# Raw Bass kernel for a four-layer pre-norm GNN: sorted-edge windowed segment sums, indirect gathers, and a pipelined message MLP with a node MLP epilogue

A Trainium2 kernel in raw Bass, reviewed for correctness before it was run.

## The reference

~~~python
import numpy as np
import jax
import jax.numpy as jnp
def _softmax(x, axis=-1):
    return jax.nn.softmax(x, axis=axis)
def _gelu(x):
    return jax.nn.gelu(x, approximate=True)
def _silu(x):
    return jax.nn.silu(x)
def _sigmoid(x):
    return jax.nn.sigmoid(x)
def _layernorm(x, axis=-1, eps=1e-05):
    m = jnp.mean(x, axis=axis, keepdims=True)
    v = jnp.var(x, axis=axis, keepdims=True)
    return (x - m) / jnp.sqrt(v + eps)
def _scatter_add(tgt, idx, src, axis=0):
    return tgt.at[idx].add(src)
def _segment_sum(src, seg, n):
    return jax.ops.segment_sum(src, seg, n)
kernel_name = 'mk_gnn_preln_d4_gnn_r32_cd4fd2'
def setup_inputs(seed: int=0):
    np.random.seed(seed)
    _w = jnp.asarray
    def _rec_inputs():
        import jax
        import jax.numpy as jnp
        _gk = jax.random.key(seed)
        x = -8.49e-07 + 0.004471 * jax.random.normal(jax.random.fold_in(_gk, 1), (3125, 64), jnp.float32)
        _s = jax.random.randint(jax.random.fold_in(_gk, 2), (25000,), 0, 3125, jnp.int32)
        _d = jax.random.randint(jax.random.fold_in(_gk, 3), (25000,), 0, 3125, jnp.int32)
        _loop = jnp.arange(3125, dtype=jnp.int32)
        src = jnp.concatenate([_s, _d, _loop])
        dst = jnp.concatenate([_d, _s, _loop])
        _o = jnp.argsort(dst, stable=True)
        src = src[_o]
        dst = dst[_o]
        edge_attr_64 = -8.16379e-05 + 0.999858 * jax.random.normal(jax.random.fold_in(_gk, 12), (53125, 64), jnp.float32)
        edge_weight = jax.random.uniform(jax.random.fold_in(_gk, 14), (53125,), jnp.float32, 0.0, 0.999998)
        return (x, src, dst, edge_attr_64, edge_weight)
    x, src, dst, edge_attr_64, edge_weight = _rec_inputs()
    def _L0_gnn_setup():
        import jax, jax.numpy as jnp
        import numpy as np
        NUM_NODES = 3125
        EMB_DIM = 64
        N_LAYERS = 3
        N_EDGES = 37500
        key = jax.random.key(seed)
        k_emb, k_edge = jax.random.split(key)
        limit = float(np.sqrt(6.0 / (NUM_NODES + EMB_DIM)))
        emb = jax.random.uniform(k_emb, (NUM_NODES, EMB_DIM), jnp.float32, -limit, limit)
        edge_index = jax.random.randint(k_edge, (2, N_EDGES), 0, NUM_NODES, dtype=jnp.int64)
        return {'emb': emb, 'edge_index': edge_index}
    _L0_gnn_all = _L0_gnn_setup()
    _L0_gnn_in = {k: v for k, v in _L0_gnn_all.items() if k in ()}
    del _L0_gnn_all
    def _L1_gnn_setup():
        import jax, jax.numpy as jnp
        import numpy as np
        N_NODES = 50000
        N_EDGES = 25000
        D_IN = 64
        D_OUT = 64
        def _gcn_conv(x, edge_index, edge_weight, W, b):
            n = x.shape[0]
            loop = jnp.arange(n, dtype=edge_index.dtype)
            row = jnp.concatenate([edge_index[0], loop])
            col = jnp.concatenate([edge_index[1], loop])
            w = jnp.concatenate([edge_weight, jnp.ones((n,), dtype=edge_weight.dtype)])
            deg = jax.ops.segment_sum(w, col, num_segments=n)
            dinv = jnp.where(deg > 0, jax.lax.rsqrt(jnp.where(deg > 0, deg, 1.0)), 0.0)
            norm = dinv[row] * w * dinv[col]
            h = x @ W
            msg = h[row] * norm[:, None]
            out = jax.ops.segment_sum(msg, col, num_segments=n)
            return out + b
        key = jax.random.key(seed)
        k1, k2, k3, k4 = jax.random.split(key, 4)
        ins = jax.random.normal(k1, (N_NODES, D_IN), dtype=jnp.float32)
        edge_index = jax.random.randint(k2, (2, N_EDGES), 0, N_NODES, dtype=jnp.int64)
        edge_attr = jax.random.uniform(k3, (N_EDGES,), dtype=jnp.float32)
        W = jax.random.normal(k4, (D_IN, D_OUT), dtype=jnp.float32) * (1.0 / np.sqrt(D_IN))
        b = jnp.zeros((D_OUT,), dtype=jnp.float32)
        return {'ins': ins, 'edge_index': edge_index, 'edge_attr': edge_attr, 'W': W, 'b': b}
    _L1_gnn_all = _L1_gnn_setup()
    _L1_gnn_in = {k: v for k, v in _L1_gnn_all.items() if k in ('W', 'b')}
    del _L1_gnn_all
    def _L2_gnn_setup():
        import jax, jax.numpy as jnp
        import numpy as np
        N_NODES = 3125
        N_EDGES = 50000
        D_IN = 64
        D_OUT = 64
        key = jax.random.key(seed)
        k1, k2, k3, k4, k5 = jax.random.split(key, 5)
        feat = jax.random.normal(k1, (N_NODES, D_IN), dtype=jnp.float32)
        W_self = jax.random.normal(k2, (D_OUT, D_IN), dtype=jnp.float32) * (1.0 / np.sqrt(D_IN))
        W_neigh = jax.random.normal(k3, (D_OUT, D_IN), dtype=jnp.float32) * (1.0 / np.sqrt(D_IN))
        src = jax.random.randint(k4, (N_EDGES,), 0, N_NODES, dtype=jnp.int32)
        dst = jax.random.randint(k5, (N_EDGES,), 0, N_NODES, dtype=jnp.int32)
        return {'feat': feat, 'W_self': W_self, 'W_neigh': W_neigh, 'src': src, 'dst': dst}
    _L2_gnn_all = _L2_gnn_setup()
    _L2_gnn_in = {k: v for k, v in _L2_gnn_all.items() if k in ('W_self', 'W_neigh')}
    del _L2_gnn_all
    def _L3_gnn_setup():
        import jax, jax.numpy as jnp
        import numpy as np
        N, D = (3125, 64)
        E, DE = (50000, 64)
        MSG_H, MSG_OUT = (128, 64)
        NODE_H = 128
        LN_EPS = 1e-05
        key = jax.random.key(seed)
        ks = jax.random.split(key, 10)
        def glorot(k, shape):
            fan_in = shape[0]
            return jax.random.normal(k, shape, jnp.float32) / jnp.sqrt(jnp.float32(fan_in))
        return {'nodes': jax.random.normal(ks[0], (N, D), jnp.float32), 'edges': jax.random.normal(ks[1], (E, DE), jnp.float32), 'senders': jax.random.randint(ks[2], (E,), 0, N, jnp.int32), 'receivers': jax.random.randint(ks[3], (E,), 0, N, jnp.int32), 'msg_W1': glorot(ks[4], (2 * D + DE, MSG_H)), 'msg_b1': jnp.zeros((MSG_H,), jnp.float32), 'msg_W2': glorot(ks[5], (MSG_H, MSG_OUT)), 'msg_b2': jnp.zeros((MSG_OUT,), jnp.float32), 'node_W1': glorot(ks[6], (D + MSG_OUT, NODE_H)), 'node_b1': jnp.zeros((NODE_H,), jnp.float32), 'node_W2': glorot(ks[7], (NODE_H, D)), 'node_b2': jnp.zeros((D,), jnp.float32), 'ln_scale': jnp.ones((D,), jnp.float32), 'ln_offset': jnp.zeros((D,), jnp.float32)}
    _L3_gnn_all = _L3_gnn_setup()
    _L3_gnn_in = {k: v for k, v in _L3_gnn_all.items() if k in ('msg_W1', 'msg_b1', 'msg_W2', 'msg_b2', 'node_W1', 'node_b1', 'node_W2', 'node_b2', 'ln_scale', 'ln_offset')}
    del _L3_gnn_all
    return {'x': x, 'src': src, 'dst': dst, 'edge_attr_64': edge_attr_64, 'edge_weight': edge_weight, 'L1_gnn_W': _L1_gnn_in['W'], 'L1_gnn_b': _L1_gnn_in['b'], 'L2_gnn_W_self': _L2_gnn_in['W_self'], 'L2_gnn_W_neigh': _L2_gnn_in['W_neigh'], 'L3_gnn_msg_W1': _L3_gnn_in['msg_W1'], 'L3_gnn_msg_b1': _L3_gnn_in['msg_b1'], 'L3_gnn_msg_W2': _L3_gnn_in['msg_W2'], 'L3_gnn_msg_b2': _L3_gnn_in['msg_b2'], 'L3_gnn_node_W1': _L3_gnn_in['node_W1'], 'L3_gnn_node_b1': _L3_gnn_in['node_b1'], 'L3_gnn_node_W2': _L3_gnn_in['node_W2'], 'L3_gnn_node_b2': _L3_gnn_in['node_b2'], 'L3_gnn_ln_scale': _L3_gnn_in['ln_scale'], 'L3_gnn_ln_offset': _L3_gnn_in['ln_offset']}
def reference(x, src, dst, edge_attr_64, edge_weight, L1_gnn_W, L1_gnn_b, L2_gnn_W_self, L2_gnn_W_neigh, L3_gnn_msg_W1, L3_gnn_msg_b1, L3_gnn_msg_W2, L3_gnn_msg_b2, L3_gnn_node_W1, L3_gnn_node_b1, L3_gnn_node_W2, L3_gnn_node_b2, L3_gnn_ln_scale, L3_gnn_ln_offset):
    import jax
    import jax.numpy as jnp
    def _L0_gnn_ref(emb, edge_index):
        import jax, jax.numpy as jnp
        import numpy as np
        NUM_NODES = 3125
        EMB_DIM = 64
        N_LAYERS = 3
        N_EDGES = 37500
        row, col = (edge_index[0], edge_index[1])
        num_nodes = emb.shape[0]
        ones = jnp.ones(row.shape[0], dtype=emb.dtype)
        deg = jax.ops.segment_sum(ones, col, num_segments=num_nodes)
        deg_inv_sqrt = jnp.where(deg > 0, jax.lax.rsqrt(jnp.maximum(deg, 1.0)), 0.0)
        norm = deg_inv_sqrt[row] * deg_inv_sqrt[col]
        def lgconv(x):
            msgs = x[row] * norm[:, None]
            return jax.ops.segment_sum(msgs, col, num_segments=num_nodes)
        x = emb
        acc = x
        for _ in range(N_LAYERS):
            x = lgconv(x)
            acc = acc + x
        return acc / (N_LAYERS + 1)
    def _L1_gnn_ref(ins, edge_index, edge_attr, W, b):
        import jax, jax.numpy as jnp
        import numpy as np
        N_NODES = 50000
        N_EDGES = 25000
        D_IN = 64
        D_OUT = 64
        def _gcn_conv(x, edge_index, edge_weight, W, b):
            n = x.shape[0]
            loop = jnp.arange(n, dtype=edge_index.dtype)
            row = jnp.concatenate([edge_index[0], loop])
            col = jnp.concatenate([edge_index[1], loop])
            w = jnp.concatenate([edge_weight, jnp.ones((n,), dtype=edge_weight.dtype)])
            deg = jax.ops.segment_sum(w, col, num_segments=n)
            dinv = jnp.where(deg > 0, jax.lax.rsqrt(jnp.where(deg > 0, deg, 1.0)), 0.0)
            norm = dinv[row] * w * dinv[col]
            h = x @ W
            msg = h[row] * norm[:, None]
            out = jax.ops.segment_sum(msg, col, num_segments=n)
            return out + b
        x = _gcn_conv(ins, edge_index, edge_attr, W, b)
        return jax.nn.relu(x)
    def _L2_gnn_ref(feat, W_self, W_neigh, src, dst):
        import jax, jax.numpy as jnp
        import numpy as np
        N_NODES = 3125
        N_EDGES = 50000
        D_IN = 64
        D_OUT = 64
        n = feat.shape[0]
        msgs = feat[src]
        summed = jax.ops.segment_sum(msgs, dst, num_segments=n)
        deg = jax.ops.segment_sum(jnp.ones((dst.shape[0],), feat.dtype), dst, num_segments=n)
        h_neigh = summed / jnp.maximum(deg, 1.0)[:, None]
        return feat @ W_self.T + h_neigh @ W_neigh.T
    def _L3_gnn_ref(nodes, edges, senders, receivers, msg_W1, msg_b1, msg_W2, msg_b2, node_W1, node_b1, node_W2, node_b2, ln_scale, ln_offset):
        import jax, jax.numpy as jnp
        import numpy as np
        N, D = (3125, 64)
        E, DE = (50000, 64)
        MSG_H, MSG_OUT = (128, 64)
        NODE_H = 128
        LN_EPS = 1e-05
        x = jnp.concatenate([nodes[senders], nodes[receivers], edges], axis=-1)
        h = jax.nn.relu(x @ msg_W1 + msg_b1)
        messages = jax.nn.relu(h @ msg_W2 + msg_b2)
        agg = jax.ops.segment_sum(messages, receivers, num_segments=nodes.shape[0])
        y = jnp.concatenate([nodes, agg], axis=-1)
        y = jax.nn.relu(y @ node_W1 + node_b1)
        y = y @ node_W2 + node_b2
        mean = jnp.mean(y, axis=-1, keepdims=True)
        var = jnp.var(y, axis=-1, keepdims=True)
        y = (y - mean) * jax.lax.rsqrt(var + LN_EPS) * ln_scale + ln_offset
        return nodes + y
    edge_index = jnp.stack([src, dst])
    h = jnp.maximum(_layernorm(x, axis=-1), 0.0)
    x = x + _L0_gnn_ref(h, edge_index)
    h = jnp.maximum(_layernorm(x, axis=-1), 0.0)
    x = x + _L1_gnn_ref(h, edge_index, edge_weight, L1_gnn_W, L1_gnn_b)
    h = jnp.maximum(_layernorm(x, axis=-1), 0.0)
    x = x + _L2_gnn_ref(h, L2_gnn_W_self, L2_gnn_W_neigh, src, dst)
    h = jnp.maximum(_layernorm(x, axis=-1), 0.0)
    x = x + _L3_gnn_ref(h, edge_attr_64, src, dst, L3_gnn_msg_W1, L3_gnn_msg_b1, L3_gnn_msg_W2, L3_gnn_msg_b2, L3_gnn_node_W1, L3_gnn_node_b1, L3_gnn_node_W2, L3_gnn_node_b2, L3_gnn_ln_scale, L3_gnn_ln_offset)
    return x
_drawn_inputs = setup_inputs
def setup_inputs(seed=0):
    import zlib
    import numpy as np
    out = dict(_drawn_inputs(seed))
    spreads = {'L1_gnn_b': (0.0, 0.1),
     'L3_gnn_msg_b1': (0.0, 0.1),
     'L3_gnn_msg_b2': (0.0, 0.1),
     'L3_gnn_node_b1': (0.0, 0.427),
     'L3_gnn_node_b2': (0.0, 0.31),
     'L3_gnn_ln_scale': (1.0, 0.2),
     'L3_gnn_ln_offset': (0.0, 0.1)}
    factors = {}
    for name, (base, spread) in spreads.items():
        noise = np.random.default_rng([zlib.crc32(name.encode()), seed]).standard_normal(out[name].shape)
        drawn = base * np.exp(spread * noise) if base else spread * noise
        out[name] = jnp.asarray(drawn.astype(out[name].dtype))
    for name, factor in factors.items():
        out[name] = (out[name] * factor).astype(out[name].dtype)
    return out
~~~

## The kernel

A first version; none has passed the check yet.

The kernel runs all four GNN layers in one program. Edges are sorted by destination and cut into 416 tiles of 128. Each tile's segment sum is a one-hot matmul into a 128-node window, which VectorE adds at a register-held offset. Source rows come by indirect DMA from a DRAM table rewritten before each pass. In the last layer the receiver half of the first message matmul is precomputed per node and expanded by a transposed one-hot, in a software pipeline over TensorE and ScalarE. Hand-placed semaphores order five engines with four buffer slots.

~~~python
from contextlib import ExitStack
import concourse.bass as bass
from concourse import mybir
F32 = mybir.dt.float32
I32 = mybir.dt.int32
ALU = mybir.AluOpType
ACT = mybir.ActivationFunctionType
AX = mybir.AxisListType
N = 3125
E = 53125
D = 64
HID = 128
NP, NC = 125, 25
P = 128
T = -(-E // P)
FULL = E // P
TAIL = E - FULL * P
G = 4
Q = 4
IT = T // (G * Q)
ROUNDS = -(-NC // 4)
LAST_GROUP = T // G - 1
LAST_EDGES = E - LAST_GROUP * G * P
EPS = 1e-5
W = 128
assert T == G * Q * IT and NP * NC == N
PASS_DEG, PASS_L0, PASS_L1, PASS_L2, PASS_L3 = 0, 1, 4, 5, 6
NPASS = 7
def build(nc, x, src, dst, edge_attr, edge_weight, w1, b1, w2s, w2n, mw1, mb1, mw2, mb2,
          nw1, nb1, nw2, nb2, ln_scale, ln_offset, out):
    with ExitStack() as ctx:
        def sb(name, shape, dt=F32):
            return ctx.enter_context(nc.sbuf_tensor(name, shape, dt))
        def sem(name):
            return ctx.enter_context(nc.semaphore(name))
        table = nc.dram_tensor("table", [N, D], F32, kind="Internal").ap()
        pr_table = nc.dram_tensor("pr_table", [N + W, HID], F32, kind="Internal").ap()
        drel_flat = nc.dram_tensor("drel_flat", [T * P], F32, kind="Internal").ap()
        raw_dst = sb("raw_dst", [P, 4, P], I32)
        raw_src = sb("raw_src", [P, 4, P], I32)
        raw_w = sb("raw_w", [P, 4, P])
        drel_t = sb("drel_t", [P, 4, P])
        src_t = sb("src_t", [P, 4, P])
        drel = sb("drel", [P, 4 * P])
        src_i = sb("src_i", [P, 4 * P], I32)
        wcol = sb("wcol", [P, 4 * P])
        base_row = sb("base_row", [1, T], I32)
        ident = sb("ident", [P, P])
        iota_i = sb("iota_i", [P, P], I32)
        iota_row = sb("iota_row", [P, P])
        iota_ip = sb("iota_ip", [P, 1], I32)
        iota_p = sb("iota_p", [P, 1])
        ones_row = sb("ones_row", [1, P])
        neg_half = sb("neg_half", [P, NC])
        w1_sb = sb("w1_sb", [D, D])
        w2s_sb = sb("w2s_sb", [D, D])
        w2n_sb = sb("w2n_sb", [D, D])
        w2s_t = sb("w2s_t", [D, D])
        w2n_t = sb("w2n_t", [D, D])
        mw1_se = sb("mw1_se", [P, HID])
        mw1_r = sb("mw1_r", [D, HID])
        mb1_sb = sb("mb1_sb", [HID, 1])
        mw2_sb = sb("mw2_sb", [HID, D])
        mb2_row = sb("mb2_row", [1, G, D])
        nw1_h = sb("nw1_h", [D, HID])
        nw1_a = sb("nw1_a", [D, HID])
        nb1_sb = sb("nb1_sb", [HID, 1])
        nw2_sb = sb("nw2_sb", [HID, D])
        b1_bc = sb("b1_bc", [P, D])
        nb2_bc = sb("nb2_bc", [P, D])
        scale_bc = sb("scale_bc", [P, D])
        offset_bc = sb("offset_bc", [P, D])
        xs = sb("xs", [NP, NC, D])
        hs = sb("hs", [NP, NC, D])
        cur = sb("cur", [NP, NC, D])
        tmp = sb("tmp", [NP, NC, D])
        total = sb("total", [NP, NC, D])
        st_a = sb("st_a", [NP, NC])
        st_b = sb("st_b", [NP, NC])
        st_c = sb("st_c", [NP, NC])
        deg = sb("deg", [NP, NC, 2])
        dinv0 = sb("dinv0", [NP, NC])
        dinv0sq = sb("dinv0sq", [NP, NC])
        dinv1 = sb("dinv1", [NP, NC])
        rdeg = sb("rdeg", [NP, NC])
        h_t = sb("h_t", [D, NC, NP])
        acc_t = sb("acc_t", [D, N + W])
        acc_deg = sb("acc_deg", [2, N + W])
        pr_sb = sb("pr_sb", [NP, NC, HID])
        y1_t = sb("y1_t", [HID, 2, 4 * NP])
        X = sb("X", [P, Q, G, 2 * D])
        idx = sb("idx", [P, Q, G], I32)
        ow = sb("ow", [P, Q, G, 2])
        onehot = sb("onehot", [P, Q, G, W])
        onehot_t = sb("onehot_t", [P, Q, G * P])
        drel_bc = sb("drel_bc", [P, Q, G * P])
        prw = sb("prw", [W, Q, G, HID])
        x_t = sb("x_t", [P, 2, G * P])
        hid_t = sb("hid_t", [HID, 2, G * P])
        msg = sb("msg", [P, 2, G, D])
        big = ctx.enter_context(nc.psum_tensor("big", [P, 4, 512], F32))
        seg = ctx.enter_context(nc.psum_tensor("seg", [P, 4, 512], F32))
        big_nodes = big[:, :, :].rearrange("p a b -> p (a b)")[0:NP, 0:NC * D].rearrange("p (c d) -> p c d", d=D)
        ld_edges, ld_x, ld_w, ld_base = sem("ld_edges"), sem("ld_x"), sem("ld_w"), sem("ld_base")
        fills = sem("fills")
        pads = sem("pads")
        drel_stored = sem("drel_stored")
        gathered = [sem(f"gathered{q}") for q in range(Q)]
        idx_ready = [sem(f"idx_ready{q}") for q in range(Q)]
        onehot_ready = [sem(f"onehot_ready{q}") for q in range(Q)]
        seg_done = [sem(f"seg_done{q}") for q in range(Q)]
        acc_done = [sem(f"acc_done{q}") for q in range(Q)]
        edges_loaded = [sem(f"edges_loaded{q}") for q in range(Q)]
        drel_loaded = [sem(f"drel_loaded{q}") for q in range(Q)]
        prw_loaded = [sem(f"prw_loaded{q}") for q in range(Q)]
        onehot_t_ready = [sem(f"onehot_t_ready{q}") for q in range(Q)]
        transposed = [sem(f"transposed{r}") for r in range(2)]
        x_t_ready = [sem(f"x_t_ready{r}") for r in range(2)]
        hid_done = [sem(f"hid_done{r}") for r in range(2)]
        hid_ready = [sem(f"hid_ready{r}") for r in range(2)]
        msg_done = [sem(f"msg_done{r}") for r in range(2)]
        msg_ready = [sem(f"msg_ready{r}") for r in range(2)]
        acc_step = sem("acc_step")
        dve_chain = sem("dve_chain")
        pool_chain = sem("pool_chain")
        acc_cleared = sem("acc_cleared")
        table_ready, table_stored = sem("table_ready"), sem("table_stored")
        rstd_in, rstd_out = sem("rstd_in"), sem("rstd_out")
        gathers_begun = sem("gathers_begun")
        events = {}
        def ev(name):
            if name not in events:
                events[name] = sem(name)
            return events[name]
        block = ctx.enter_context(nc.Block())
        @block.sync
        def _(sp):
            sp.dma_start(xs[:, :, :], x.rearrange("(p c) d -> p c d", c=NC)).then_inc(ld_x, 16)
            sp.wait_ge(pads, 3)
            for raw, flat in ((raw_dst, dst), (raw_src, src), (raw_w, edge_weight)):
                sp.dma_start(raw[:, 0:3, :], flat[0:3 * P * P].rearrange("(c p e) -> p c e", p=P, e=P)).then_inc(ld_edges, 16)
                sp.dma_start(raw[0:FULL - 3 * P, 3, :], flat[3 * P * P:FULL * P].rearrange("(p e) -> p e", e=P)).then_inc(ld_edges, 16)
                sp.dma_start(raw[FULL - 3 * P:T - 3 * P, 3, 0:TAIL], flat[FULL * P:E].rearrange("(p e) -> p e", p=1)).then_inc(ld_edges, 16)
            sp.dma_start(base_row[:, 0:FULL], dst[0:FULL * P].rearrange("(a t e) -> a t e", a=1, e=P)[:, :, 0],
                         allow_slow_non_contiguous=True).then_inc(ld_base, 16)
            sp.dma_start(base_row[:, FULL:T], dst[FULL * P:FULL * P + 1].rearrange("(a t) -> a t", a=1)).then_inc(ld_base, 16)
            loads = [(w1_sb[:, :], w1), (w2s_sb[:, :], w2s), (w2n_sb[:, :], w2n),
                     (mw1_se[0:D, :], mw1[0:D, :]), (mw1_se[D:2 * D, :], mw1[2 * D:3 * D, :]), (mw1_r[:, :], mw1[D:2 * D, :]),
                     (mb1_sb[:, :], mb1.rearrange("(p a) -> p a", a=1)), (mw2_sb[:, :], mw2),
                     (nw1_h[:, :], nw1[0:D, :]), (nw1_a[:, :], nw1[D:2 * D, :]),
                     (nb1_sb[:, :], nb1.rearrange("(p a) -> p a", a=1)), (nw2_sb[:, :], nw2),
                     (b1_bc[:, :], b1.partition_broadcast(P)), (nb2_bc[:, :], nb2.partition_broadcast(P)),
                     (scale_bc[:, :], ln_scale.partition_broadcast(P)), (offset_bc[:, :], ln_offset.partition_broadcast(P))]
            loads += [(mb2_row[:, j, :], mb2.rearrange("(a d) -> a d", a=1)) for j in range(G)]
            for a, b in loads:
                sp.dma_start(a, b).then_inc(ld_w, 16)
            sp.wait_ge(ev("drel_t_ready"), 1)
            sp.dma_start(drel_flat[0:3 * P * P].rearrange("(c p e) -> p c e", p=P, e=P), drel_t[:, 0:3, :]).then_inc(drel_stored, 16)
            sp.dma_start(drel_flat[3 * P * P:T * P].rearrange("(p e) -> p e", e=P), drel_t[0:T - 3 * P, 3, :]).then_inc(drel_stored, 16)
            sp.wait_ge(fills, 7)
            sp.dma_start(pr_table[N:N + W, :], ident[:, :]).then_inc(ev("pr_stored"), 16)
            for k in range(6):
                sp.wait_ge(table_ready, k + 1)
                sp.dma_start(table.rearrange("(p c) d -> p c d", c=NC), cur[:, :, :]).then_inc(table_stored, 16)
            sp.wait_ge(ev("pr_ready"), 1)
            sp.dma_start(pr_table[0:N, :].rearrange("(p c) h -> p c h", c=NC), pr_sb[:, :, :]).then_inc(ev("pr_stored"), 16)
            sp.wait_ge(ev("pr_stored"), 32)
            sp.wait_ge(drel_stored, 32)
            def l3_loads(it, q, base, edges):
                sp.wait_ge(seg_done[q], PASS_L3 * IT + it)
                if edges == G * P:
                    sp.dma_start(X[:, q, :, D:2 * D],
                                 edge_attr[bass.ds(base * P, G * P), :].rearrange("(j e) d -> e j d", e=P)).then_inc(edges_loaded[q], 16)
                else:
                    whole = edges // P
                    sp.dma_start(X[:, q, 0:whole, D:2 * D],
                                 edge_attr[base * P:(base + whole) * P, :].rearrange("(j e) d -> e j d", e=P)).then_inc(edges_loaded[q], 16)
                    sp.dma_start(X[0:edges - whole * P, q, whole, D:2 * D],
                                 edge_attr[(base + whole) * P:E, :]).then_inc(edges_loaded[q], 16)
                sp.dma_start(drel_bc[:, q, :], drel_flat[bass.ds(base * P, G * P)].partition_broadcast(P)).then_inc(drel_loaded[q], 16)
                _, nodes = nc.values_load_multi_w_load_instructions(
                    base_row[0:1, bass.ds(base, G)], engines=[sp.engine], min_val=0, max_val=N - 1,
                    skip_runtime_bounds_check_because="dst holds node numbers")
                for j in range(G):
                    sp.dma_start(prw[:, q, j, :], pr_table[bass.ds(nodes[j], W), :]).then_inc(prw_loaded[q], 16)
            with sp.Fori(0, IT - 1) as it:
                for q in range(Q):
                    l3_loads(it, q, it * (Q * G) + q * G, G * P)
            for q in range(Q):
                l3_loads(IT - 1, q, (IT - 1) * Q * G + q * G, G * P if q < Q - 1 else LAST_EDGES)
            sp.wait_ge(ev("out_ready"), 1)
            sp.dma_start(out.rearrange("(p c) d -> p c d", c=NC), xs[:, :, :]).then_inc(ev("out_stored"), 16)
            sp.wait_ge(ev("out_stored"), 16)
        @block.gpsimd
        def _(pool):
            pool.memset(raw_dst[:, 3, :], 1000000).then_inc(pads, 1)
            pool.memset(raw_src[:, 3, :], 0).then_inc(pads, 1)
            pool.memset(raw_w[:, 3, :], 0.0).then_inc(pads, 1)
            pool.memset(ident[:, :], 0.0).then_inc(pool_chain, 1)
            pool.iota(iota_i[:, :], [[1, P]], base=0, channel_multiplier=0).then_inc(pool_chain, 1)
            pool.iota(iota_ip[:, :], [[1, 1]], base=0, channel_multiplier=1).then_inc(pool_chain, 1)
            pool.wait_ge(pool_chain, 3)
            pool.affine_select(out=ident[:, :], in_=ident[:, :], compare_op=ALU.not_equal, fill=1.0,
                               base=0, pattern=[[-1, P]], channel_multiplier=1).then_inc(fills, 1)
            pool.tensor_copy(iota_row[:, :], iota_i[:, :]).then_inc(fills, 1)
            pool.tensor_copy(iota_p[:, :], iota_ip[:, :]).then_inc(fills, 1)
            pool.memset(ones_row[:, :], 1.0).then_inc(fills, 1)
            pool.memset(neg_half[:, :], -0.5).then_inc(fills, 1)
            pool.memset(ow[:, :, :, :], 1.0).then_inc(fills, 1)
            pool.memset(X[:, :, :, :], 0.0).then_inc(fills, 1)
            def powers(k):
                pool.wait_ge(rstd_in, k)
                pool.tensor_tensor(st_b[:, :], st_a[:, :], neg_half[0:NP, :], ALU.pow).then_inc(rstd_out, 1)
            def gathers(g):
                pool.wait_ge(table_stored, 16 * (g + 1))
                with pool.Fori(0, IT) as it:
                    for q in range(Q):
                        pool.wait_ge(idx_ready[q], g * IT + it + 1)
                        pool.wait_ge(seg_done[q], (g + 1) * IT + it)
                        pool.sem_inc(gathers_begun, 1)
                        for j in range(G):
                            pool.indirect_dma_start(
                                out=X[:, q, j, 0:D], out_offset=None, in_=table,
                                in_offset=bass.IndirectOffsetOnAxis(ap=idx[:, q, j:j + 1], axis=0)).then_inc(gathered[q], 16)
            pool.wait_ge(fills, 7)
            powers(1)
            powers(2)
            powers(3)
            for g in range(3):
                gathers(g)
            powers(4)
            gathers(3)
            powers(5)
            gathers(4)
            powers(6)
            gathers(5)
            powers(7)
        def evacuate_h(act, layer):
            for k in range(ROUNDS):
                chunks = min(4, NC - 4 * k)
                act.wait_ge(ev(f"h_ps_{layer}"), k + 1)
                nc.scalar.copy(h_t[:, 4 * k:4 * k + chunks, :],
                               seg[0:D, k % 4, 0:chunks * NP].rearrange("d (c p) -> d c p", p=NP)).then_inc(ev(f"h_t_{layer}"), 1)
        @block.scalar
        def _(act):
            def copy_idx(n, g, it, q):
                act.wait_ge(seg_done[q], n)
                nc.scalar.copy(idx[:, q, :], src_i[:, bass.ds(it * (Q * G) + q * G, G)]).then_inc(idx_ready[q], 1)
            act.wait_ge(ev("edge_cols"), 3)
            act.wait_ge(fills, 7)
            with act.Fori(0, IT) as it:
                for q in range(Q):
                    act.wait_ge(seg_done[q], it)
                    nc.scalar.copy(ow[:, q, :, 1], wcol[:, bass.ds(it * (Q * G) + q * G, G)]).then_inc(ev(f"ow_ready{q}"), 1)
            for g in range(5):
                with act.Fori(0, IT) as it:
                    for q in range(Q):
                        copy_idx((g + 1) * IT + it, g, it, q)
                if g == 3:
                    evacuate_h(act, "L2")
            evacuate_h(act, "L3")
            for k in range(ROUNDS):
                chunks = min(4, NC - 4 * k)
                act.wait_ge(ev("pr_ps"), k + 1)
                op = nc.scalar.copy(pr_sb[:, 4 * k:4 * k + chunks, :],
                                    big[0:NP, k % 4, 0:chunks * HID].rearrange("p (c h) -> p c h", h=HID))
                op.then_inc(ev("pr_copied"), 1)
            act.wait_ge(ev("pr_copied"), ROUNDS)
            act.sem_inc(ev("pr_ready"), 1)
            with act.Fori(0, IT) as it:
                for q in range(Q):
                    copy_idx(PASS_L3 * IT + it, 5, it, q)
                for s in range(Q + 2):
                    if s < Q:
                        r, k = s % 2, it * 2 + s // 2
                        act.wait_ge(transposed[r], k + 1)
                        act.wait_ge(hid_done[r], k)
                        nc.scalar.copy(x_t[:, r, :], big[:, r, :]).then_inc(x_t_ready[r], 1)
                    if 1 <= s <= Q:
                        r, k = (s - 1) % 2, it * 2 + (s - 1) // 2
                        act.wait_ge(hid_done[r], k + 1)
                        act.wait_ge(msg_done[r], k)
                        nc.scalar.activation(hid_t[:, r, :], big[:, 2 + r, :], ACT.Relu, bias=mb1_sb[:, 0:1]).then_inc(hid_ready[r], 1)
                    if s >= 2:
                        q = s - 2
                        r, k = q % 2, it * 2 + q // 2
                        act.wait_ge(msg_done[r], k + 1)
                        if q >= 2:
                            act.wait_ge(seg_done[q - 2], PASS_L3 * IT + it + 1)
                        else:
                            act.wait_ge(seg_done[q + 2], PASS_L3 * IT + it)
                        nc.scalar.activation(msg[:, r, :, :], seg[:, 2 + r, 0:G * D].rearrange("p (j d) -> p j d", d=D),
                                             ACT.Relu).then_inc(msg_ready[r], 1)
            for k in range(ROUNDS):
                cols = min(4, NC - 4 * k) * NP
                act.wait_ge(ev("y1_ps"), k + 1)
                if k >= 2:
                    act.wait_ge(ev("y1_used"), k - 1)
                nc.scalar.activation(y1_t[:, k % 2, 0:cols], seg[:, k % 4, 0:cols], ACT.Relu, bias=nb1_sb[:, 0:1]).then_inc(ev("y1_ready"), 1)
        @block.tensor
        def _(pe):
            def edge_pass(n0, lhs, more=None):
                with pe.Fori(0, IT) as it:
                    for q in range(Q):
                        more(it, q)
                        pe.wait_ge(onehot_ready[q], n0 + it + 1)
                        pe.wait_ge(acc_done[q], n0 + it)
                        for j in range(G):
                            a = lhs(q, j)
                            op = nc.tensor.matmul(seg[0:a.shape[1], q, j * W:(j + 1) * W], a, onehot[:, q, j, :],
                                                  start=True, stop=True)
                        op.then_inc(seg_done[q], 1)
            def wait_rows(g):
                def f(it, q):
                    pe.wait_ge(gathered[q], 16 * G * (g * IT + it + 1))
                return f
            def wait_ow(it, q):
                pe.wait_ge(ev(f"ow_ready{q}"), it + 1)
            def turn_acc(name):
                for q in range(Q):
                    pe.wait_ge(acc_done[q], turn_acc.passes * IT)
                for c in range(NC):
                    op = nc.tensor.transpose(big_nodes[:, c, :], acc_t[:, c:N:NC], ident[0:D, 0:D])
                op.then_inc(ev(name), 1)
            def turn_h(layer):
                pe.wait_ge(ev(f"h_{layer}"), 1)
                for k in range(ROUNDS):
                    if k >= 4:
                        pe.wait_ge(ev(f"h_t_{layer}"), k - 3)
                    for c in range(4 * k, min(4 * k + 4, NC)):
                        op = nc.tensor.transpose(seg[0:D, k % 4, (c % 4) * NP:(c % 4 + 1) * NP], hs[:, c, :], ident[0:NP, 0:NP])
                    op.then_inc(ev(f"h_ps_{layer}"), 1)
            pe.wait_ge(fills, 7)
            pe.wait_ge(ev("drel_t_ready"), 1)
            pe.wait_ge(ev("src_t_ready"), 1)
            for b, t in enumerate((drel_t, src_t, raw_w)):
                for c in range(4):
                    op = nc.tensor.transpose(big[:, b, c * P:(c + 1) * P], t[:, c, :], ident[:, :])
                op.then_inc(ev("cols_ps"), 1)
            pe.wait_ge(ld_w, 16 * 20)
            nc.tensor.transpose(big[0:D, 3, 0:D], w2s_sb[:, :], ident[0:D, 0:D])
            nc.tensor.transpose(big[0:D, 3, D:2 * D], w2n_sb[:, :], ident[0:D, 0:D]).then_inc(ev("w2_ps"), 1)
            edge_pass(0, lambda q, j: ow[:, q, j, :], wait_ow)
            for q in range(Q):
                pe.wait_ge(acc_done[q], IT)
            pe.wait_ge(ev("w2_t"), 2)
            for c in range(NC):
                op = nc.tensor.transpose(big[0:NP, 0, 2 * c:2 * c + 2], acc_deg[:, c:N:NC], ident[0:2, 0:2])
            op.then_inc(ev("deg_ps"), 1)
            rows = lambda q, j: X[:, q, j, 0:D]
            for g in range(3):
                edge_pass((g + 1) * IT, rows, wait_rows(g))
                turn_acc.passes = g + 2
                turn_acc(f"sum_ps{g}")
            edge_pass(PASS_L1 * IT, rows, wait_rows(3))
            turn_acc.passes = 5
            turn_acc("sum_ps3")
            pe.wait_ge(ev("conv1_in"), 1)
            for k in range(ROUNDS):
                if k >= 4:
                    pe.wait_ge(ev("conv1_t"), k - 3)
                for c in range(4 * k, min(4 * k + 4, NC)):
                    op = nc.tensor.transpose(seg[0:D, k % 4, (c % 4) * NP:(c % 4 + 1) * NP], cur[:, c, :], ident[0:NP, 0:NP])
                op.then_inc(ev("conv1_ps"), 1)
            pe.wait_ge(ev("conv1_t"), ROUNDS)
            for c in range(NC):
                op = nc.tensor.matmul(big_nodes[:, c, :], h_t[:, c, :], w1_sb[:, :], start=True, stop=True)
            op.then_inc(ev("conv1_out"), 1)
            turn_h("L2")
            pe.wait_ge(ev("h_t_L2"), ROUNDS)
            for c in range(NC):
                op = nc.tensor.matmul(big_nodes[:, c, :], h_t[:, c, :], w2s_t[:, :], start=True, stop=True)
            op.then_inc(ev("self_out"), 1)
            edge_pass(PASS_L2 * IT, rows, wait_rows(4))
            for q in range(Q):
                pe.wait_ge(acc_done[q], 6 * IT)
            pe.wait_ge(ev("self_kept"), 1)
            for c in range(NC):
                op = nc.tensor.matmul(big_nodes[:, c, :], acc_t[:, c:N:NC], w2n_t[:, :], start=True, stop=True)
            op.then_inc(ev("neigh_out"), 1)
            turn_h("L3")
            pe.wait_ge(ev("h_t_L3"), ROUNDS)
            for k in range(ROUNDS):
                if k >= 4:
                    pe.wait_ge(ev("pr_copied"), k - 3)
                for c in range(4 * k, min(4 * k + 4, NC)):
                    op = nc.tensor.matmul(big[0:NP, k % 4, (c % 4) * HID:(c % 4 + 1) * HID], h_t[:, c, :], mw1_r[:, :], start=True, stop=True)
                op.then_inc(ev("pr_ps"), 1)
            pe.wait_ge(ev("pr_copied"), ROUNDS)
            n0 = PASS_L3 * IT
            with pe.Fori(0, IT) as it:
                for s in range(Q + 3):
                    if s < Q:
                        r, k = s % 2, it * 2 + s // 2
                        pe.wait_ge(gathered[s], 16 * G * (5 * IT + it + 1))
                        pe.wait_ge(edges_loaded[s], (it + 1) * 16)
                        pe.wait_ge(x_t_ready[r], k)
                        for j in range(G):
                            op = nc.tensor.transpose(big[:, r, j * P:(j + 1) * P], X[:, s, j, :], ident[:, :])
                        op.then_inc(transposed[r], 1)
                    if 1 <= s <= Q:
                        q = s - 1
                        r, k = q % 2, it * 2 + q // 2
                        pe.wait_ge(x_t_ready[r], k + 1)
                        pe.wait_ge(hid_ready[r], k)
                        pe.wait_ge(onehot_t_ready[q], it + 1)
                        pe.wait_ge(prw_loaded[q], (it + 1) * (16 * G))
                        for j in range(G):
                            nc.tensor.matmul(big[:, 2 + r, j * P:(j + 1) * P], prw[:, q, j, :],
                                             onehot_t[:, q, j * P:(j + 1) * P], start=True, stop=False,
                                             skip_group_check=True)
                        op = nc.tensor.matmul(big[:, 2 + r, :], mw1_se[:, :], x_t[:, r, :], start=False, stop=True,
                                              skip_group_check=True)
                        op.then_inc(hid_done[r], 1)
                    if 2 <= s <= Q + 1:
                        q = s - 2
                        r, k = q % 2, it * 2 + q // 2
                        pe.wait_ge(hid_ready[r], k + 1)
                        pe.wait_ge(msg_ready[r], k)
                        for j in range(G):
                            nc.tensor.matmul(seg[:, 2 + r, j * D:(j + 1) * D], hid_t[:, r, j * P:(j + 1) * P],
                                             mw2_sb[:, :], start=True, stop=False, skip_group_check=True)
                        op = nc.tensor.matmul(seg[:, 2 + r, 0:G * D], ones_row[:, :], mb2_row[:, :, :].rearrange("a j d -> a (j d)"),
                                              start=False, stop=True, skip_group_check=True)
                        op.then_inc(msg_done[r], 1)
                    if s >= 3:
                        q = s - 3
                        r, k = q % 2, it * 2 + q // 2
                        pe.wait_ge(msg_ready[r], k + 1)
                        pe.wait_ge(onehot_ready[q], n0 + it + 1)
                        if q >= 2:
                            pe.wait_ge(acc_done[q - 2], n0 + it + 1)
                        else:
                            pe.wait_ge(acc_done[q + 2], n0 + it)
                        for j in range(G):
                            op = nc.tensor.matmul(seg[0:D, r, j * W:(j + 1) * W], msg[:, r, j, :], onehot[:, q, j, :],
                                                  start=True, stop=True)
                        op.then_inc(seg_done[q], 1)
            for q in range(Q):
                pe.wait_ge(acc_done[q], NPASS * IT)
            for k in range(ROUNDS):
                n = min(4, NC - 4 * k)
                if k >= 4:
                    pe.wait_ge(ev("y1_ready"), k - 3)
                nc.tensor.matmul(seg[:, k % 4, 0:n * NP], nw1_h[:, :], h_t[:, 4 * k:4 * k + n, :], start=True, stop=False)
                nc.tensor.matmul(seg[:, k % 4, 0:n * NP], nw1_a[:, :],
                                 acc_t[:, 0:N].rearrange("d (p c) -> d c p", c=NC)[:, 4 * k:4 * k + n, :],
                                 start=False, stop=True).then_inc(ev("y1_ps"), 1)
            for k in range(ROUNDS):
                pe.wait_ge(ev("y1_ready"), k + 1)
                for c in range(4 * k, min(4 * k + 4, NC)):
                    op = nc.tensor.matmul(big_nodes[:, c, :], y1_t[:, k % 2, (c % 4) * NP:(c % 4 + 1) * NP], nw2_sb[:, :], start=True, stop=True)
                op.then_inc(ev("y1_used"), 1)
        @block.vector
        def _(dve):
            links = [0]
            pows = [0]
            def link(op):
                links[0] += 1
                op.then_inc(dve_chain, 1)
                dve.wait_ge(dve_chain, links[0])
            def per_node(v):
                return v[:, :].rearrange("p (c a) -> p c a", a=1).broadcast_to([NP, NC, D])
            def per_feature(v):
                return v[0:NP, :].rearrange("p (a d) -> p a d", a=1).broadcast_to([NP, NC, D])
            def invsqrt():
                pows[0] += 1
                dve.wait_ge(rstd_out, pows[0])
            def normalize(dst_, src_):
                link(dve.tensor_reduce(st_a[:, :], src_, AX.X, ALU.add))
                link(dve.tensor_scalar(st_c[:, :], st_a[:, :], 1.0 / D, None, ALU.mult))
                link(dve.tensor_tensor(dst_, src_, per_node(st_c), ALU.subtract))
                link(dve.tensor_tensor(tmp[:, :, :], dst_, dst_, ALU.mult))
                link(dve.tensor_reduce(st_c[:, :], tmp[:, :, :], AX.X, ALU.add))
                dve.tensor_scalar(st_a[:, :], st_c[:, :], 1.0 / D, EPS, ALU.mult, ALU.add).then_inc(rstd_in, 1)
                invsqrt()
                link(dve.tensor_tensor(dst_, dst_, per_node(st_b), ALU.mult))
            def pre_ln():
                normalize(hs[:, :, :], xs[:, :, :])
                link(dve.tensor_scalar(hs[:, :, :], hs[:, :, :], 0.0, None, ALU.max))
            def clear_acc():
                link(dve.memset(acc_t[:, :], 0.0))
            def edge_pass(n, weighted=False, acc=acc_t, rows=D, l3=False):
                with dve.Fori(0, IT) as it:
                    for q in range(Q):
                        base = it * (Q * G) + q * G
                        dve.wait_ge(seg_done[q], n * IT + it)
                        for j in range(G):
                            t = base + j
                            if weighted:
                                op = dve.tensor_scalar(onehot[:, q, j, :], iota_row[:, :], drel[:, bass.ds(t, 1)], wcol[:, bass.ds(t, 1)],
                                                       ALU.is_equal, ALU.mult)
                            else:
                                op = dve.tensor_scalar(onehot[:, q, j, :], iota_row[:, :], drel[:, bass.ds(t, 1)], None, ALU.is_equal)
                        op.then_inc(onehot_ready[q], 1)
                        if l3:
                            dve.wait_ge(drel_loaded[q], (it + 1) * 16)
                            dve.tensor_scalar(onehot_t[:, q, :], drel_bc[:, q, :], iota_p[:, 0:1], None, ALU.is_equal).then_inc(onehot_t_ready[q], 1)
                    for q in range(Q):
                        base = it * (Q * G) + q * G
                        bank = q % 2 if l3 else q
                        _, nodes = nc.values_load_multi_w_load_instructions(
                            base_row[0:1, bass.ds(base, G)], engines=[dve.engine], min_val=0, max_val=N - 1,
                            skip_runtime_bounds_check_because="dst holds node numbers")
                        dve.wait_ge(seg_done[q], n * IT + it + 1)
                        for j in range(G):
                            dve.wait_ge(acc_step, n * T + base + j)
                            window = acc[:, bass.ds(nodes[j], W)]
                            dve.tensor_tensor(window, window, seg[0:rows, bank, j * W:(j + 1) * W], ALU.add).then_inc(acc_step, 1)
                        dve.wait_ge(acc_step, n * T + base + G)
                        dve.sem_inc(acc_done[q], 1)
            dve.wait_ge(ld_edges, 9 * 16)
            dve.tensor_copy(src_t[:, :, :], raw_src[:, :, :]).then_inc(ev("src_t_ready"), 1)
            dve.tensor_tensor(drel_t[:, :, :], raw_dst[:, :, :], raw_dst[:, :, 0:1].broadcast_to([P, 4, P]), ALU.subtract).then_inc(ev("drel_t_ready"), 1)
            dve.wait_ge(ev("cols_ps"), 3)
            dve.tensor_copy(drel[:, :], big[:, 0, :]).then_inc(ev("edge_cols"), 1)
            dve.tensor_copy(src_i[:, :], big[:, 1, :]).then_inc(ev("edge_cols"), 1)
            dve.tensor_copy(wcol[:, :], big[:, 2, :]).then_inc(ev("edge_cols"), 1)
            dve.wait_ge(ev("edge_cols"), 3)
            dve.wait_ge(ev("w2_ps"), 1)
            dve.tensor_copy(w2s_t[:, :], big[0:D, 3, 0:D]).then_inc(ev("w2_t"), 1)
            dve.tensor_copy(w2n_t[:, :], big[0:D, 3, D:2 * D]).then_inc(ev("w2_t"), 1)
            dve.wait_ge(ev("w2_t"), 2)
            dve.wait_ge(ld_x, 16)
            dve.wait_ge(fills, 7)
            dve.wait_ge(ld_base, 32)
            link(dve.memset(acc_deg[:, :], 0.0))
            pre_ln()
            edge_pass(PASS_DEG, acc=acc_deg, rows=2)
            dve.wait_ge(ev("deg_ps"), 1)
            link(dve.tensor_copy(deg[:, :, :], big[0:NP, 0, 0:2 * NC].rearrange("p (c a) -> p c a", a=2)))
            link(dve.tensor_scalar(rdeg[:, :], deg[:, :, 0], 1.0, None, ALU.max))
            dve.tensor_copy(st_a[:, :], rdeg[:, :]).then_inc(rstd_in, 1)
            link(dve.tensor_scalar(st_c[:, :], deg[:, :, 0], 0.0, None, ALU.is_gt))
            invsqrt()
            link(dve.tensor_tensor(dinv0[:, :], st_b[:, :], st_c[:, :], ALU.mult))
            link(dve.tensor_tensor(dinv0sq[:, :], dinv0[:, :], dinv0[:, :], ALU.mult))
            link(dve.reciprocal(rdeg[:, :], rdeg[:, :]))
            link(dve.tensor_scalar(deg[:, :, 1], deg[:, :, 1], 1.0, None, ALU.add))
            link(dve.tensor_scalar(dinv1[:, :], deg[:, :, 1], 0.0, None, ALU.is_gt))
            link(dve.tensor_tensor(st_c[:, :], deg[:, :, 1], dinv1[:, :], ALU.mult))
            link(dve.tensor_tensor(st_c[:, :], st_c[:, :], dinv1[:, :], ALU.subtract))
            dve.tensor_scalar(st_a[:, :], st_c[:, :], 1.0, None, ALU.add).then_inc(rstd_in, 1)
            invsqrt()
            link(dve.tensor_tensor(dinv1[:, :], dinv1[:, :], st_b[:, :], ALU.mult))
            link(dve.tensor_copy(total[:, :, :], hs[:, :, :]))
            link(dve.tensor_tensor(cur[:, :, :], hs[:, :, :], per_node(dinv0), ALU.mult))
            for g in range(3):
                clear_acc()
                dve.sem_inc(table_ready, 1)
                edge_pass(PASS_L0 + g)
                dve.wait_ge(ev(f"sum_ps{g}"), 1)
                link(dve.tensor_tensor(tmp[:, :, :], big_nodes, per_node(dinv0), ALU.mult))
                link(dve.tensor_tensor(total[:, :, :], total[:, :, :], tmp[:, :, :], ALU.add))
                if g < 2:
                    dve.wait_ge(table_stored, 16 * (g + 1))
                    link(dve.tensor_tensor(cur[:, :, :], big_nodes, per_node(dinv0sq), ALU.mult))
            link(dve.tensor_scalar(total[:, :, :], total[:, :, :], 0.25, None, ALU.mult))
            link(dve.tensor_tensor(xs[:, :, :], xs[:, :, :], total[:, :, :], ALU.add))
            pre_ln()
            link(dve.tensor_tensor(cur[:, :, :], hs[:, :, :], per_node(dinv1), ALU.mult))
            clear_acc()
            dve.sem_inc(table_ready, 1)
            edge_pass(PASS_L1, weighted=True)
            dve.wait_ge(ev("sum_ps3"), 1)
            dve.wait_ge(table_stored, 16 * 4)
            dve.tensor_tensor(cur[:, :, :], cur[:, :, :], big_nodes, ALU.add).then_inc(ev("conv1_in"), 1)
            for k in range(ROUNDS):
                chunks = min(4, NC - 4 * k)
                dve.wait_ge(ev("conv1_ps"), k + 1)
                dve.tensor_copy(h_t[:, 4 * k:4 * k + chunks, :],
                                seg[0:D, k % 4, 0:chunks * NP].rearrange("d (c p) -> d c p", p=NP)).then_inc(ev("conv1_t"), 1)
            dve.wait_ge(ev("conv1_out"), 1)
            link(dve.tensor_tensor(tmp[:, :, :], big_nodes, per_node(dinv1), ALU.mult))
            link(dve.tensor_tensor(tmp[:, :, :], tmp[:, :, :], per_feature(b1_bc), ALU.add))
            link(dve.scalar_tensor_tensor(xs[:, :, :], tmp[:, :, :], 0.0, xs[:, :, :], ALU.max, ALU.add))
            pre_ln()
            link(dve.tensor_copy(cur[:, :, :], hs[:, :, :]))
            clear_acc()
            dve.sem_inc(table_ready, 1)
            dve.sem_inc(ev("h_L2"), 1)
            dve.wait_ge(ev("self_out"), 1)
            dve.tensor_copy(total[:, :, :], big_nodes).then_inc(ev("self_kept"), 1)
            edge_pass(PASS_L2)
            dve.wait_ge(ev("self_kept"), 1)
            link(dve.tensor_tensor(xs[:, :, :], xs[:, :, :], total[:, :, :], ALU.add))
            dve.wait_ge(ev("neigh_out"), 1)
            link(dve.tensor_tensor(tmp[:, :, :], big_nodes, per_node(rdeg), ALU.mult))
            link(dve.tensor_tensor(xs[:, :, :], xs[:, :, :], tmp[:, :, :], ALU.add))
            pre_ln()
            dve.wait_ge(table_stored, 16 * 5)
            link(dve.tensor_copy(cur[:, :, :], hs[:, :, :]))
            clear_acc()
            dve.sem_inc(table_ready, 1)
            dve.sem_inc(ev("h_L3"), 1)
            edge_pass(PASS_L3, l3=True)
            dve.wait_ge(ev("y1_used"), ROUNDS)
            link(dve.tensor_tensor(total[:, :, :], big_nodes, per_feature(nb2_bc), ALU.add))
            normalize(cur[:, :, :], total[:, :, :])
            link(dve.tensor_tensor(cur[:, :, :], cur[:, :, :], per_feature(scale_bc), ALU.mult))
            link(dve.tensor_tensor(cur[:, :, :], cur[:, :, :], per_feature(offset_bc), ALU.add))
            link(dve.tensor_tensor(hs[:, :, :], hs[:, :, :], cur[:, :, :], ALU.add))
            dve.tensor_tensor(xs[:, :, :], xs[:, :, :], hs[:, :, :], ALU.add).then_inc(ev("out_ready"), 1)
_INS = ['x', 'src', 'dst', 'edge_attr_64', 'edge_weight', 'L1_gnn_W', 'L1_gnn_b', 'L2_gnn_W_self', 'L2_gnn_W_neigh',
        'L3_gnn_msg_W1', 'L3_gnn_msg_b1', 'L3_gnn_msg_W2', 'L3_gnn_msg_b2', 'L3_gnn_node_W1', 'L3_gnn_node_b1',
        'L3_gnn_node_W2', 'L3_gnn_node_b2', 'L3_gnn_ln_scale', 'L3_gnn_ln_offset']
_OUTS = [((N, D), 'float32')]
def kernel(**inputs):
    import numpy as _np
    import concourse.bacc as _bacc
    from concourse import mybir as _mybir
    from concourse.bass_utils import run_bass_kernel_spmd as _run
    nc = _bacc.Bacc("TRN2", target_bir_lowering=False, num_devices=1)
    arrays, args = {}, []
    for name in _INS:
        a = _np.ascontiguousarray(inputs[name])
        arrays[f"in_{name}_dram"] = a
        args.append(nc.dram_tensor(f"in_{name}_dram", a.shape, _mybir.dt.from_np(a.dtype), kind="ExternalInput").ap())
    for i, (shape, dtype) in enumerate(_OUTS):
        dt = _mybir.dt.from_np(_np.dtype(dtype))
        args.append(nc.dram_tensor(f"out_{i}_dram", shape, dt, kind="ExternalOutput").ap())
    build(nc, *args)
    r = _run(nc, [arrays], core_ids=[0])
    got = tuple(r.results[0][f"out_{i}_dram"] for i in range(len(_OUTS)))
    return got[0]
~~~

## The check

The check is the build for the chip, then a run in the instruction-level simulator with its race detector on. The run must end, and the outputs must be finite and agree with the reference within bounds. The ways it can end:

A. it passes
B. a data race: two accesses to the same memory (SBUF, PSUM or DRAM) that nothing orders, a PSUM bank conflict among them
C. a semaphore race: a wait that different increments can meet, or an increment or clear that is not ordered with a wait and can change what the wait sees
D. deadlock or hang: instructions wait on each other for ever, whether the build finds the cycle, the simulator stops, or the run times out
E. NaN or inf turns up in an output or on the way
F. wrong values: finite, but they differ from the reference by more than the check allows
G. a read of memory that was never written or still holds another tile's data, or an access out of bounds
H. the build refuses the kernel: no space, an operand or instruction that the hardware rules do not allow, or a check of the builder such as low-precision accumulation
I. the chip stops the program with an error

## The review, before the run

**Sizes.** T=416, IT=26, ROUNDS=7, FULL=415, TAIL=5, LAST_EDGES=389. SBUF comes to about 166 KB per partition. PSUM is exactly eight banks. About 100 semaphores are used.

**Checked and found safe**
- Window: self loops put every node in the sorted list, so 128 edges span at most 128 nodes. Padded edges get a huge `drel` and match nothing.
- Initial data: `raw_*[:, 3, :]`, `X`, `ow`, the accumulators and the extra rows of `pr_table` are all written before use.
- `ld_edges` (9 DMAs), `ld_w` (20), `ld_base` (2) and `drel_stored` (2) are waited on only at their full totals.
- Gathers: idx and `X` are reused only after `seg_done[q]`. `gathered[q]` is waited on in steps of 64, with four DMAs in flight.
- Table: each rewrite follows `table_ready`, which follows the previous pass's `seg_done`. `cur` is protected by `table_stored`, directly or through the gathers.
- `powers(1..7)` match the seven `rstd_in` increments in order.
- Accumulator windows are serialised by `acc_step`. PE reads them only after `acc_done`.
- The L3 ring of `transposed`, `x_t_ready`, `hid_*` and `msg_*` closes with no cycle. Banks are released by their evacuation.
- Normalisation, degree and GCN algebra match the reference.

**Least trusted: `edges_loaded[3]` on the last trip.** PE waits uniformly: `pe.wait_ge(edges_loaded[s], (it + 1) * 16)`. For 25 trips SP issues one DMA per slot.

The last call has `edges=389`, so `whole=3`. The `else` branch issues two DMAs, each with `.then_inc(edges_loaded[q], 16)`. The count goes from 400 to 432, while PE at it=25 waits for 416.

Either DMA's increments, or a mixture, can meet that wait. The Trainium skill, "DMA: Bandwidth & Descriptors", says DMAs on one queue complete unordered, and two in flight must not share a semaphore at an intermediate wait.

The following transpose reads `X[:, 3, 3, :]`, including the five rows of the second DMA. The `gathered` wait does not cover it, and `prw_loaded` is waited on only later. Timing will probably be benign because the gathers are slower, but nothing orders the accesses. A strict detector should name the wait, or otherwise the data race on `X`.

**Second fault, later: the node MLP deadlocks.** PE's first loop issues all seven rounds before any second matmul. At k=6 it waits `y1_ready >= 3`.

ScalarE's third round (k=2) first waits `y1_used >= 1`, because `y1_t` has two slots. `y1_used` is incremented only in PE's second loop, after k=6. PE and ScalarE wait on each other for ever. This comes after the L3 pass, so a detector that stops at the race reports first.

**Third fault, hidden behind both: PSUM groups.** Four `start=True, stop=False` matmuls write column blocks of one bank, then one `start=False` matmul covers all of them. `skip_group_check=True` silences the group check.

By the Trainium skill, "PSUM — Partial Sum Buffer", each start clears the written-bits of the whole bank across the quadrants it writes. Only block j=3 keeps its bits. For j=0..2 the closing matmul overwrites, so the receiver term is lost in `big[:, 2 + r, :]`. In `seg[:, 2 + r, :]` only the bias remains. Those values would be finite and far wrong.

**Build risk.** Doubtful places are two register-offset pointer scalars in one `tensor_scalar`, `pow` on GpSimd, and register pressure from the dynamic waits. No notes forbid these.

**Chances:** A 1%, B 15%, C 41%, D 27%, E 1%, F 4%, G 2%, H 8%, I 1%.

Forecast: C

## The result

The version failed with a semaphore race.

~~~text
SemaphoreRace: PE (I-1976) waits for semaphore $130 edges_loaded3 >= 416, which can be met by SP (I-396) (incremented it to 416) and also by SP (I-397) (incremented it to 432): on hardware the wait may pass after either.
~~~

## The repair

A later version passed the same check. Against the failing version:

~~~diff
--- before.py
+++ after.py
@@ -127,6 +127,7 @@
         table_ready, table_stored = sem("table_ready"), sem("table_stored")
         rstd_in, rstd_out = sem("rstd_in"), sem("rstd_out")
         gathers_begun = sem("gathers_begun")
+        tail_loaded = sem("tail_loaded")
         events = {}
         def ev(name):
             if name not in events:
@@ -174,7 +175,8 @@
                 else:
                     whole = edges // P
                     sp.dma_start(X[:, q, 0:whole, D:2 * D],
-                                 edge_attr[base * P:(base + whole) * P, :].rearrange("(j e) d -> e j d", e=P)).then_inc(edges_loaded[q], 16)
+                                 edge_attr[base * P:(base + whole) * P, :].rearrange("(j e) d -> e j d", e=P)).then_inc(tail_loaded, 16)
+                    sp.wait_ge(tail_loaded, 16)
                     sp.dma_start(X[0:edges - whole * P, q, whole, D:2 * D],
                                  edge_attr[(base + whole) * P:E, :]).then_inc(edges_loaded[q], 16)
                 sp.dma_start(drel_bc[:, q, :], drel_flat[bass.ds(base * P, G * P)].partition_broadcast(P)).then_inc(drel_loaded[q], 16)
@@ -405,23 +407,22 @@
                         pe.wait_ge(hid_ready[r], k)
                         pe.wait_ge(onehot_t_ready[q], it + 1)
                         pe.wait_ge(prw_loaded[q], (it + 1) * (16 * G))
-                        for j in range(G):
-                            nc.tensor.matmul(big[:, 2 + r, j * P:(j + 1) * P], prw[:, q, j, :],
-                                             onehot_t[:, q, j * P:(j + 1) * P], start=True, stop=False,
-                                             skip_group_check=True)
-                        op = nc.tensor.matmul(big[:, 2 + r, :], mw1_se[:, :], x_t[:, r, :], start=False, stop=True,
-                                              skip_group_check=True)
+                        nc.tensor.matmul(big[:, 2 + r, :], mw1_se[:, :], x_t[:, r, :], start=True, stop=True)
+                        for j in range(G):
+                            op = nc.tensor.matmul(big[:, 2 + r, j * P:(j + 1) * P], prw[:, q, j, :],
+                                                  onehot_t[:, q, j * P:(j + 1) * P], start=False, stop=True,
+                                                  skip_group_check=True)
                         op.then_inc(hid_done[r], 1)
                     if 2 <= s <= Q + 1:
                         q = s - 2
                         r, k = q % 2, it * 2 + q // 2
                         pe.wait_ge(hid_ready[r], k + 1)
                         pe.wait_ge(msg_ready[r], k)
-                        for j in range(G):
-                            nc.tensor.matmul(seg[:, 2 + r, j * D:(j + 1) * D], hid_t[:, r, j * P:(j + 1) * P],
-                                             mw2_sb[:, :], start=True, stop=False, skip_group_check=True)
-                        op = nc.tensor.matmul(seg[:, 2 + r, 0:G * D], ones_row[:, :], mb2_row[:, :, :].rearrange("a j d -> a (j d)"),
-                                              start=False, stop=True, skip_group_check=True)
+                        nc.tensor.matmul(seg[:, 2 + r, 0:G * D], ones_row[:, :], mb2_row[:, :, :].rearrange("a j d -> a (j d)"),
+                                         start=True, stop=True)
+                        for j in range(G):
+                            op = nc.tensor.matmul(seg[:, 2 + r, j * D:(j + 1) * D], hid_t[:, r, j * P:(j + 1) * P],
+                                                  mw2_sb[:, :], start=False, stop=True, skip_group_check=True)
                         op.then_inc(msg_done[r], 1)
                     if s >= 3:
                         q = s - 3
@@ -438,19 +439,21 @@
                         op.then_inc(seg_done[q], 1)
             for q in range(Q):
                 pe.wait_ge(acc_done[q], NPASS * IT)
-            for k in range(ROUNDS):
-                n = min(4, NC - 4 * k)
-                if k >= 4:
-                    pe.wait_ge(ev("y1_ready"), k - 3)
-                nc.tensor.matmul(seg[:, k % 4, 0:n * NP], nw1_h[:, :], h_t[:, 4 * k:4 * k + n, :], start=True, stop=False)
-                nc.tensor.matmul(seg[:, k % 4, 0:n * NP], nw1_a[:, :],
-                                 acc_t[:, 0:N].rearrange("d (p c) -> d c p", c=NC)[:, 4 * k:4 * k + n, :],
-                                 start=False, stop=True).then_inc(ev("y1_ps"), 1)
-            for k in range(ROUNDS):
-                pe.wait_ge(ev("y1_ready"), k + 1)
-                for c in range(4 * k, min(4 * k + 4, NC)):
-                    op = nc.tensor.matmul(big_nodes[:, c, :], y1_t[:, k % 2, (c % 4) * NP:(c % 4 + 1) * NP], nw2_sb[:, :], start=True, stop=True)
-                op.then_inc(ev("y1_used"), 1)
+            for k in range(ROUNDS + 1):
+                if k < ROUNDS:
+                    n = min(4, NC - 4 * k)
+                    if k >= 4:
+                        pe.wait_ge(ev("y1_ready"), k - 3)
+                    nc.tensor.matmul(seg[:, k % 4, 0:n * NP], nw1_h[:, :], h_t[:, 4 * k:4 * k + n, :], start=True, stop=False)
+                    nc.tensor.matmul(seg[:, k % 4, 0:n * NP], nw1_a[:, :],
+                                     acc_t[:, 0:N].rearrange("d (p c) -> d c p", c=NC)[:, 4 * k:4 * k + n, :],
+                                     start=False, stop=True).then_inc(ev("y1_ps"), 1)
+                if k >= 1:
+                    pe.wait_ge(ev("y1_ready"), k)
+                    for c in range(4 * k - 4, min(4 * k, NC)):
+                        op = nc.tensor.matmul(big_nodes[:, c, :], y1_t[:, (k - 1) % 2, (c % 4) * NP:(c % 4 + 1) * NP], nw2_sb[:, :],
+                                              start=True, stop=True)
+                    op.then_inc(ev("y1_used"), 1)
         @block.vector
         def _(dve):
             links = [0]
~~~

## Which parts matter

Each of these was run through the same check:

- the repair without its part at lines 408 to 413 (from `for j in range(G):`) of the failing version: gave wrong values ("output 0 (3125, 64): relative error 1.837e-01 (under 2e-2 is asked for); farthest at (2003, 40): -0.12749266624450684 for 2.125253677368164")
- the repair without its part at lines 420 to 424 (from `for j in range(G):`) of the failing version: gave wrong values ("output 0 (3125, 64): relative error 4.017e-01 (under 2e-2 is asked for); farthest at (1852, 60): -1.0581237077713013 for 2.3677589893341064")
- the repair without its part at lines 441 to 453 (from `for k in range(ROUNDS):`) of the failing version: deadlocked ("DeadlockException: Deadlock detected! / simulate(): machine quiescent with 54 timeline(s) still parked — deadlock: /   core 0 I-1280: parked on SemWait { wait: SyncWait { sync_type: semaphore, id: 183, ant_name: Some("y1_used"), wait_mode: sem_ge_imm, wait_value: Some(1), wait_reg: None }, receive_overhead_ns: 8 }")
- only the part of the repair at lines 130 to 130 (from `events = {}`) of the failing version: failed with a semaphore race, as before
- only the part of the repair at lines 408 to 413 (from `for j in range(G):`) of the failing version: failed with a semaphore race, as before
- only the part of the repair at lines 420 to 424 (from `for j in range(G):`) of the failing version: failed with a semaphore race, as before

## Why

The race lies in `l3_loads` on SP. For 25 trips the branch `if edges == G * P:` issues one DMA per slot and raises `edges_loaded[q]` by 16. For slot 3 that brings the semaphore to 25 × 16 = 400.

The last call passes `LAST_EDGES`. This is 53125 − 103 × 512 = 389 edges, so `whole` is 3 and the `else` branch runs. It issues two DMAs: one for three whole blocks, and one for the remaining five rows, `X[0:edges - whole * P, q, whole, D:2 * D]`. Both carry `.then_inc(edges_loaded[q], 16)`, and nothing stands between them.

The semaphore therefore goes from 400 to 416 to 432. PE keeps its uniform count, `pe.wait_ge(edges_loaded[s], (it + 1) * 16)`, which is 416 on the last trip (it = 25).

The first DMA's increment meets that wait, and the second's can meet it too. The message says this: SP I-396 raises it to 416, I-397 to 432, and PE I-1976 waits for 416. After the wait PE transposes `X[:, s, j, :]` for all four blocks, including the five rows of the second DMA. No wait before that transpose covers those rows: `gathered` counts other DMAs, and `prw_loaded` for that slot is waited on later.

The cure is the edit in the `else` branch, together with the declaration of `tail_loaded`. The first DMA now raises `tail_loaded`. SP waits for 16 there before it issues the second DMA, which alone raises `edges_loaded[3]` from 400 to 416. When PE sees 416, both transfers have landed. This orders the accesses and does not merely quiet the checker.

The runs agree. The three runs that drop another part but keep the tail edit all get past the race, to wrong values or to the deadlock. The declaration alone, and each of the two matmul edits alone, still fail with a semaphore race. The tail edit without the other parts was not run.

The other parts cure separate faults hidden behind the race:

- **Lines 408 to 413 and 420 to 424.** Four `start=True` matmuls wrote blocks of one PSUM bank, and one `start=False` matmul then covered them all. Each start clears the written-bits of the bank, so only the block of j=3 kept its bits. The closing matmul overwrote blocks 0 to 2 and added only to block 3. The repair issues the full-width matmul first with `start=True`, which sets the bits of all the columns it covers, and then accumulates the narrow ones. Without these parts the relative error is 1.837e-01 and 4.017e-01 respectively.
- **Lines 441 to 453.** In code order, PE's first loop holds `pe.wait_ge(ev("y1_ready"), k - 3)`, which asks for 3 at k=6. PE's second loop, which follows, holds the only increments of `y1_used`. ScalarE's round k=2 waits for `y1_used` >= 1 before the activation that would raise `y1_ready` to 3. So PE waits for ScalarE in its first loop, and ScalarE waits for an increment in PE's second. The repair interleaves the two loops. Without it the run parks on `y1_used` >= 1.

Another cure would give the five-row DMA its own semaphore for PE to wait on in the last trip, or have PE wait for 432 there; since PE's loop is one `pe.Fori(0, IT)`, either needs that trip handled apart (not run). The runs do not show whether the five rows would actually have been read early in the simulator's timing.

## On a chip

Yes, it could do harm: PE could transpose slot 3 before the five tail rows land, and so use the previous trip's edge attributes for five real edges, with no error from the race itself and depending on timing. As printed, this version would also hang later, in the node MLP. This rests on the Trainium skill, "DMA: Bandwidth & Descriptors", which says that two DMAs in flight on one semaphore can fill each other's count and reports stale reads observed on trn2. No chip run is shown.

## The review in hindsight

The review was right in letter and cause. The deciding step was to count the special last call separately from the loop: "The count goes from 400 to 432, while PE at it=25 waits for 416." It then named the reader that would suffer, `X[:, 3, 3, :]`, and checked that neither `gathered` nor `prw_loaded` orders it in time.

It also ranked the faults correctly. The node MLP deadlock and both PSUM groups were named, and the runs without those parts confirmed each, with the deadlock parked on the very wait it quoted.

One phrase is loose: "In `seg[:, 2 + r, :]` only the bias remains" holds for blocks 0 to 2 only, since block 3 keeps its bits and is added to. The remark that timing "will probably be benign" is not settled by any run.

## What to carry to other kernels

When a last trip is peeled off and split into more DMAs than a normal trip, recount the semaphore for that trip: a waiter that still counts one increment per trip can pass on a part of the data. Give each DMA in flight its own semaphore and have the reader wait on each, or have the reader wait for the total of a shared one, or let the first raise a semaphore of its own and wait for it before issuing the second; if both still raise the reader's semaphore, the reader's old count is met by the first alone.

Where one matmul covers a PSUM bank and others add to it in column blocks, do not start each block: one way is to start once with the matmul that covers all the columns and partitions of the blocks, and accumulate the rest. When a two-slot buffer links two engines, check that the loop that frees a slot is not placed after the loop that needs it freed.
